# A change to a kernel

A Trainium2 kernel in Tile for eight cores. Each change is traced through the code before it is run; then its result is given, and at the end why.

## The inputs

From the reference program:

~~~python
kernel_name = 'mk_xattn_ffn_d2_seqx_r8_de5cae'
~~~

The reference program's inputs, by name, type and shape, before any split over the cores:

~~~text
x: bfloat16 [4, 512, 128]
ctx_768: bfloat16 [4, 32, 96]
L0_xattn_Wq: bfloat16 [128, 128]
L0_xattn_bq: bfloat16 [128]
L0_xattn_Wk: bfloat16 [96, 128]
L0_xattn_bk: bfloat16 [128]
L0_xattn_Wv: bfloat16 [96, 128]
L0_xattn_bv: bfloat16 [128]
L0_ffn_Wg: bfloat16 [128, 8]
L0_ffn_alpha: bfloat16 [8]
L0_ffn_ln_w: bfloat16 [8, 128]
L0_ffn_ln_b: bfloat16 [8, 128]
L0_ffn_fc1_w: bfloat16 [8, 128, 512]
L0_ffn_fc1_b: bfloat16 [8, 512]
L0_ffn_fc2_w: bfloat16 [8, 512, 128]
L0_ffn_fc2_b: bfloat16 [8, 128]
L1_xattn_Wq: bfloat16 [128, 128]
L1_xattn_bq: bfloat16 [128]
L1_xattn_Wk: bfloat16 [96, 128]
L1_xattn_bk: bfloat16 [128]
L1_xattn_Wv: bfloat16 [96, 128]
L1_xattn_bv: bfloat16 [128]
L1_xattn_Wo: bfloat16 [128, 128]
L1_xattn_bo: bfloat16 [128]
L1_ffn_rw1: bfloat16 [128, 128]
L1_ffn_rb1: bfloat16 [128]
L1_ffn_rw2: bfloat16 [128, 8]
L1_ffn_rb2: bfloat16 [8]
L1_ffn_we1: bfloat16 [8, 128, 512]
L1_ffn_be1: bfloat16 [8, 512]
L1_ffn_we2: bfloat16 [8, 512, 128]
L1_ffn_be2: bfloat16 [8, 128]
~~~

## The kernel

This version passes the check below. Parts that the changes do not touch are left out, as marked.

~~~python
import numpy as np
from concourse import mybir
F32 = mybir.dt.float32
F16 = mybir.dt.float16
BF16 = mybir.dt.bfloat16
U32 = mybir.dt.uint32
ALU = mybir.AluOpType
ACT = mybir.ActivationFunctionType
AX = mybir.AxisListType
ENG = mybir.EngineType
EPS = 1e-5
CLAMP = 10000.0
P = 128
E = 8
NH = 16
NK = 32
PE, AC, DV, PO = "PE", "ACT", "DVE", "POOL"
LAT = {PE: 200, AC: 150, DV: 130, PO: 110}
def input_shard_spec():
    return {
        "x": (("core_a", "core_b"), "hbm", None),
        "ctx_768": (("core_a", "core_b"), None, None),
    }
def _constants():
    eye = np.eye(P, dtype=np.float16)
    cen = (np.eye(P) - 1.0 / P).astype(np.float16)
    b = eye.copy()
    b[127, :] = -1.0
    b[:, 127] = 0.0
    blk = np.zeros((P, 4, P), np.float16)
    for c in range(4):
        for p in range(P):
            h = 4 * c + p // NK
            blk[p, c, 8 * h : 8 * h + 8] = 1.0
    mask = np.zeros((P, NH), np.float16)
    mask[np.arange(P), np.arange(P) // 8] = 1.0
    return (
        np.concatenate([eye, cen, b], axis=1),
        np.concatenate([blk.reshape(P, -1), mask], axis=1),
    )
class Event:
    def __init__(self, t=None):
        self.t = t
class Planner:
    def __init__(self, banks):
        self.free = {PE: 0, AC: 0, DV: 0, PO: 0}
        self.tasks = []
        self.banks = {b: 0 for b in banks}
        self.held = set()
    def add(self, gen, prio, start=0):
        self.tasks.append({"g": gen, "t": start, "p": prio, "op": None, "send": None})
    def _advance(self, task):
        while True:
            if task["op"] is None:
                try:
                    task["op"] = task["g"].send(task["send"])
                except StopIteration:
                    self.tasks.remove(task)
                    return False
                task["send"] = None
            op = task["op"]
            if op[0] == "wait":
                if op[1].t is None:
                    return False
                task["t"] = max(task["t"], op[1].t)
            elif op[0] == "set":
                op[1].t = task["t"]
            elif op[0] == "bank":
                cands = [b for b in op[1] if b not in self.held]
                if not cands:
                    return False
                b = min(cands, key=lambda k: self.banks[k])
                self.held.add(b)
                task["t"] = max(task["t"], self.banks[b])
                task["send"] = b
            elif op[0] == "rel":
                self.held.discard(op[1])
                self.banks[op[1]] = task["t"] - 60
            else:
                return True
            task["op"] = None
    def run(self):
        while self.tasks:
            moved = True
            while moved:
                moved = False
                for t in sorted(list(self.tasks), key=lambda k: k["p"]):
                    if t["op"] is None or t["op"][0] in ("wait", "bank"):
                        before = t["op"]
                        self._advance(t)
                        if t["op"] is not before:
                            moved = True
            ready = [t for t in self.tasks if t["op"] is not None and t["op"][0] in self.free]
            if not self.tasks:
                break
            assert ready, "planner is stuck"
            st = lambda t: max(t["t"], self.free[t["op"][0]])
            first = min(ready, key=lambda t: (st(t), t["p"]))
            eng = first["op"][0]
            same = [t for t in ready if t["op"][0] == eng and st(t) <= st(first) + 60]
            pick = min(same, key=lambda t: (t["p"], st(t)))
            eng, dur, fn = pick["op"]
            s = st(pick)
            fn()
            self.free[eng] = s + dur
            pick["t"] = s + dur + LAT[eng]
            pick["op"] = None
def kernel(tc, ins, outs):
    nc = tc.nc
    out = outs[0]
    ca_np, cb_np = _constants()
    ca_dram = nc.inline_tensor(ca_np, name="own_ca")
    cb_dram = nc.inline_tensor(cb_np, name="own_cb")
    iota_dram = nc.inline_tensor(np.tile(np.arange(8, dtype=np.float32), (P, 1)), name="own_iota")
    V, G, S = nc.vector, nc.gpsimd, nc.scalar
    mm = nc.tensor.matmul
    with tc.sbuf_pool(name="sb", bufs=1) as sb, tc.psum_pool(name="ps", bufs=1) as pp:
        cnt = [0]
        def tile(shape, dt, name=None):
            cnt[0] += 1
            return sb.tile(shape, dt, name=f"{name or 't'}_{cnt[0]}")
        banks = [pp.tile([P, 512], F32, name=f"bank{i}") for i in range(8)]
        FB, YB, CB = [0, 1, 2], [3, 4], [5, 6, 7]
        ALLB = CB + [3] + FB
        xin = tile([P, 2, P], BF16, "xin")
        ctx = tile([NK, 96], BF16, "ctx")
        ca = tile([P, 3 * P], F16, "ca")
        w0k = tile([96, P], BF16, "w0k")
        w0q = tile([P, P], BF16, "w0q")
        w0v = tile([96, P], BF16, "w0v")
        fw1 = tile([P, E, 512], BF16, "fw1")
        fw2 = tile([P, E, 4, P], BF16, "fw2")
        gw1 = tile([P, E, 512], BF16, "gw1")
        gw2 = tile([P, E, 4, P], BF16, "gw2")
        fb1 = tile([1, E, 512], BF16, "fb1")
        gb1 = tile([1, E, 512], BF16, "gb1")
        prow = tile([1, 8, P], BF16, "prow")
        bq = tile([P, 2], BF16, "bq")
        lnr = tile([2 * E, P], BF16, "lnr")
        warm = tile([P, 256], BF16, "warm")
        iota = tile([P, E], F32, "iota")
        alpha = tile([P, E], BF16, "alpha")
        w0g = tile([P, E], BF16, "w0g")
        fb2 = tile([E, P], BF16, "fb2")
        gb2 = tile([E, P], BF16, "gb2")
        cb = tile([P, 4 * P + NH], F16, "cb")
        w1k = tile([96, P], BF16, "w1k")
# ... lines 148 to 151 left out
        rw2 = tile([P, E], BF16, "rw2")
        sp, aq, gq = nc.sync, nc.scalar, nc.gpsimd
        row = lambda n: ins[n][:].unsqueeze(0)
        col = lambda n: ins[n][:].unsqueeze(1)
        exp2 = lambda w, a, b: ins[w][a:b].rearrange("e i f -> i e f")
        exp2b = lambda w, a, b: ins[w][a:b].rearrange("e (p c) d -> p e c d", c=4)
        sp.dma_start(out=ca[:], in_=ca_dram[:, :])
        aq.dma_start(out=ctx[:], in_=ins["ctx_768"].rearrange("b k c -> (b k) c"))
        sp.dma_start(out=w0k[:], in_=ins["L0_xattn_Wk"][:, :])
        aq.dma_start(out=xin[:], in_=ins["x"].rearrange("b (p h) d -> p (b h) d", h=2))
        gq.dma_start(out=prow[:, 0, :], in_=row("L0_xattn_bk"))
        gq.dma_start(out=bq[:, 0:1], in_=col("L0_xattn_bq"))
        sp.dma_start(out=w0q[:], in_=ins["L0_xattn_Wq"][:, :])
        aq.dma_start(out=lnr[0:E, :], in_=ins["L0_ffn_ln_w"][:, :])
        aq.dma_start(out=lnr[E : 2 * E, :], in_=ins["L0_ffn_ln_b"][:, :])
        gq.dma_start(out=prow[:, 1, :], in_=row("L0_xattn_bv"))
        gq.dma_start(out=w0g[:], in_=ins["L0_ffn_Wg"][:, :])
        sp.dma_start(out=fb1[:], in_=ins["L0_ffn_fc1_b"].rearrange("e f -> (e f)").unsqueeze(0))
        sp.dma_start(out=fw1[:, 0:2, :], in_=exp2("L0_ffn_fc1_w", 0, 2))
        aq.dma_start(out=w0v[:], in_=ins["L0_xattn_Wv"][:, :])
        for a, b in ((2, 5), (5, 8)):
            sp.dma_start(out=fw1[:, a:b, :], in_=exp2("L0_ffn_fc1_w", a, b))
        gq.dma_start(out=iota[:], in_=iota_dram[:, :])
        gq.dma_start(out=alpha[:], in_=ins["L0_ffn_alpha"][:].partition_broadcast(P))
        for a, b in ((0, 3), (3, 8)):
            sp.dma_start(out=fw2[:, a:b], in_=exp2b("L0_ffn_fc2_w", a, b))
        sp.dma_start(out=fb2[:], in_=ins["L0_ffn_fc2_b"][:, :])
        sp.dma_start(out=w1k[:], in_=ins["L1_xattn_Wk"][:, :])
        sp.dma_start(out=w1q[:], in_=ins["L1_xattn_Wq"][:, :])
        sp.dma_start(out=cb[:], in_=cb_dram[:, :])
        sp.dma_start(out=prow[:, 2, :], in_=row("L1_xattn_bk"))
        sp.dma_start(out=bq[:, 1:2], in_=col("L1_xattn_bq"))
        sp.dma_start(out=w1v[:], in_=ins["L1_xattn_Wv"][:, :])
        sp.dma_start(out=prow[:, 3, :], in_=row("L1_xattn_bv"))
        sp.dma_start(out=w1o[:], in_=ins["L1_xattn_Wo"][:, :])
        sp.dma_start(out=prow[:, 4, :], in_=row("L1_xattn_bo"))
        sp.dma_start(out=rw1[:], in_=ins["L1_ffn_rw1"][:, :])
        sp.dma_start(out=prow[:, 5, :], in_=row("L1_ffn_rb1"))
        sp.dma_start(out=rw2[:], in_=ins["L1_ffn_rw2"][:, :])
        sp.dma_start(out=prow[:, 6, 0:8], in_=row("L1_ffn_rb2"))
        sp.dma_start(out=gb1[:], in_=ins["L1_ffn_be1"].rearrange("e f -> (e f)").unsqueeze(0))
        for a, b in ((0, 4), (4, 8)):
            sp.dma_start(out=gw1[:, a:b, :], in_=exp2("L1_ffn_we1", a, b))
        for a, b in ((0, 4), (4, 8)):
            sp.dma_start(out=gw2[:, a:b], in_=exp2b("L1_ffn_we2", a, b))
        sp.dma_start(out=gb2[:], in_=ins["L1_ffn_be2"][:, :])
        ident, cmat, bmat = ca[:, 0:P], ca[:, P : 2 * P], ca[:, 2 * P : 3 * P]
        blk = cb[:, 0 : 4 * P].rearrange("p (c m) -> p c m", c=4)
        mask = cb[:, 4 * P : 4 * P + NH]
        pl = Planner(range(8))
        ev = {}
        def event(name):
            return ev.setdefault(name, Event())
        wait = lambda n: ("wait", event(n))
        done = lambda n: ("set", event(n))
        for n, t in {
            "x": 2300, "ctx": 2600, "ca": 3000, "w0k": 3300, "w0q": 3800, "w0v": 4000, "lnwb": 4300, "fw1_0": 5000,
            "fw1_1": 6200, "fw1_2": 7400, "w0g": 6000, "route": 7500, "fw2": 9000, "l1": 11500, "l1b": 13000,
            "gw1_0": 15500, "gw1_1": 17000,
        }.items():
            event(n).t = t
        ones = tile([1, P], F16, "ones")
        last = tile([1, P], F16, "last")
        ctxT = tile([96, 4, NK], BF16, "ctxT")
        k0T, w0qT = tile([P, NK], F16), tile([P, P], F16)
        a0, c0, v0 = tile([P, NK], F16), tile([P, NK], F32), tile([NK, P], F16)
        lnw, lnb = tile([P, E], F32), tile([P, E], F16)
        tmat = tile([P, E, P], F16)
        fw1f = tile([P, E, 4, P], F16, "fw1f")
        gw1f = tile([P, E, 4, P], F16, "gw1f")
        w0gf, alh = tile([P, E], F16), tile([P, E], F32)
# ... lines 223 to 235 left out
        with tc.manual_schedule(engines={ENG.PE, ENG.Activation, ENG.DVE, ENG.Pool}):
# ... lines 237 to 239 left out
            V.memset(last[:], 0.0)
            V.memset(last[:, 127:128], 1.0)
            half, mhalf = tile([P, 1], F32), tile([P, 1], F32)
            V.memset(half[:], 0.5)
            V.memset(mhalf[:], -0.5)
            for l in range(2):
                for h in range(2):
                    V.memset(xhT[l][h][:], 1.0)
            S.activation(out=dummy[:, 1:2], in_=dummy[:, 0:1], func=ACT.Exp)
            pl.free.update({AC: 2000, DV: 700, PO: 7000})
            def stats(src):
                st, mv = tile([P, 6], F32), tile([P, 2], F32)
                yield DV, 200, lambda: V.bn_stats(out=st[:], in_=src)
                yield DV, 85, lambda: V.bn_aggr(out=mv[:], in_=st[:])
                return mv
            def power(var, add, pw):
                u, r = tile([P, 1], F32), tile([P, 1], F32)
                yield DV, 70, lambda: V.tensor_scalar(out=u[:], in0=var, scalar1=add, scalar2=None, op0=ALU.add)
                yield PO, 505, lambda: G.tensor_tensor(out=r[:], in0=u[:], in1=(half if pw > 0 else mhalf)[:], op=ALU.pow)
                return r
            def transposed(src, dst, n=P, eng=DV, rhs=None, pools=CB, view=None):
                b = yield "bank", pools
                t = banks[b][0 : dst.shape[0], 0:n]
# ... lines 263 to 270 left out
            def set_k0():
                yield wait("ctx")
                yield wait("ca")
                yield from transposed(
                    ctx[:], ctxT[:], n=NK, rhs=ident[0:NK, 0:NK], pools=ALLB,
                    view=lambda t: t.unsqueeze(1).broadcast_to([96, 4, NK]),
                )
                yield done("ctxT")
                yield wait("w0k")
                b = yield "bank", ALLB
                t = banks[b][:, 0:NK]
                def f():
                    mm(t, lhsT=prow[:, 0, :], rhs=ones[:, 0:NK], start=True, stop=False)
                    mm(t, lhsT=w0k[:], rhs=ctxT[:, 0, :], start=False, stop=True)
                yield PE, 70, f
                yield DV, 100, lambda: V.tensor_scalar(out=k0T[:], in0=t, scalar1=P**-0.5, scalar2=None, op0=ALU.mult)
                yield "rel", b
                yield wait("w0qT")
                b = yield "bank", ALLB
                t = banks[b][:, 0 : 2 * NK].rearrange("p (a k) -> p a k", a=2)
                def f():
                    mm(t[:, 0, :], lhsT=w0qT[:], rhs=k0T[:], start=True, stop=True)
                    mm(t[:, 1, :], lhsT=bq[:, 0:1].broadcast_to([P, P]), rhs=k0T[:], start=True, stop=True)
                yield PE, 60, f
                yield DV, 100, lambda: V.tensor_copy(out=a0[:], in_=t[:, 0, :])
                yield done("a0")
                yield DV, 100, lambda: V.tensor_copy(out=c0[:], in_=t[:, 1, :])
                yield done("c0")
                yield "rel", b
            def set_q0():
                yield wait("w0q")
                yield from transposed(w0q[:], w0qT[:], eng=AC, rhs=cmat, pools=ALLB)
                yield done("w0qT")
            def set_v0():
                yield wait("w0v")
                yield wait("ctxT")
                b = yield "bank", ALLB
                t = banks[b][0:NK, 0:P]
                def f():
                    mm(t, lhsT=ones[:, 0:NK], rhs=prow[:, 1, :], start=True, stop=False)
                    mm(t, lhsT=ctxT[:, 0, :], rhs=w0v[:], start=False, stop=True)
                yield PE, 130, f
                yield AC, 160, lambda: S.copy(out=v0[:], in_=t)
                yield "rel", b
                yield done("v0")
            def set_fold():
                yield wait("lnwb")
                yield wait("ca")
                b = yield "bank", ALLB
                t = banks[b][:, 0 : 2 * E]
                yield PE, 30, lambda: mm(t, lhsT=lnr[:], rhs=ident[0 : 2 * E, 0 : 2 * E], start=True, stop=True)
                k = (1.0 + EPS) ** -0.5
                yield DV, 80, lambda: V.tensor_scalar(out=lnw[:], in0=t[:, 0:E], scalar1=k, scalar2=None, op0=ALU.mult)
                yield DV, 80, lambda: V.tensor_copy(out=lnb[:], in_=t[:, E : 2 * E])
                yield "rel", b
                for e in range(E):
                    yield DV, 163, lambda: V.tensor_scalar(
                        out=tmat[:, e, :], in0=bmat, scalar1=lnw[:, e : e + 1], scalar2=None, op0=ALU.mult
                    )
                yield DV, 80, lambda: V.tensor_copy(out=tmat[:, :, 127:128], in_=lnb[:].unsqueeze(2))
                yield done("tmat")
            def fold(dst, lhsT, w, bias, e, eng, after, name, pools):
                for a in after:
                    yield wait(a)
                b = yield "bank", pools
                t = banks[b][:, :]
                def f():
                    mm(t, lhsT=last[:], rhs=bias[:, e, :], start=True, stop=False)
                    mm(t, lhsT=lhsT, rhs=w[:, e, :], start=False, stop=True)
                yield PE, 520, f
                view = t.rearrange("i (p c) -> i c p", c=4)
                if eng == DV:
                    yield DV, 600, lambda: V.tensor_copy(out=dst[:, e], in_=view)
                else:
                    yield AC, 480, lambda: S.copy(out=dst[:, e], in_=view)
                yield "rel", b
                yield done(f"{name}{e}")
            def set_gate0():
                yield wait("w0g")
                b = yield "bank", ALLB
                t = banks[b][:, 0:E]
                yield PE, 30, lambda: mm(t, lhsT=bmat, rhs=w0g[:], start=True, stop=True)
                yield AC, 80, lambda: S.copy(out=w0gf[:], in_=t)
                yield "rel", b
                yield wait("route")
                yield DV, 80, lambda: V.tensor_copy(out=alh[:], in_=alpha[:])
                yield done("gate0")
            def rstd0(h):
                yield wait("x")
                mv = yield from stats(xin[:, h, :])
                ev[f"r0{h}"] = event(f"r0{h}")
                rs[h] = yield from power(mv[:, 1:2], EPS, -0.5)
                yield done(f"r0{h}")
            rs = [None, None]
            def chain0(h):
                xT = tile([P, P], F16)
                yield wait("x")
                yield wait("ca")
                yield from transposed(xin[:, h, :], xT[:], pools=ALLB, eng=AC if h else DV)
                yield wait("a0")
                b = yield "bank", ALLB
                t = banks[b][:, 0:NK]
                yield PE, 30, lambda: mm(t, lhsT=xT[:], rhs=a0[:], start=True, stop=True)
                yield wait(f"r0{h}")
                yield wait("c0")
                s, nm, e = tile([P, NK], F32), tile([P, 1], F32), tile([P, NK], F16)
                sm, ri, eT = tile([P, 1], F32), tile([P, 1], F32), tile([NK, P], F16)
                yield DV, 160, lambda: V.scalar_tensor_tensor(
                    out=s[:], in0=t, scalar=rs[h][:], in1=c0[:], op0=ALU.mult, op1=ALU.add
                )
                yield "rel", b
                yield DV, 100, lambda: V.tensor_reduce(out=nm[:], in_=s[:], axis=AX.X, op=ALU.max, negate=True)
                yield AC, 306, lambda: S.activation(
                    out=e[:], in_=s[:], func=ACT.Exp, bias=nm[:], scale=1.0, accum_out=sm[:]
                )
                yield done(f"exp0{h}")
                b = yield "bank", ALLB
                t1 = banks[b][0:NK, 0:P]
                yield PE, 65, lambda: mm(t1, lhsT=e[:], rhs=ident, start=True, stop=True)
                yield DV, 200, lambda: V.tensor_copy(out=eT[:], in_=t1)
                yield DV, 72, lambda: V.reciprocal(out=ri[:], in_=sm[:])
                yield "rel", b
                yield wait("v0")
                b = yield "bank", ALLB
                t2 = banks[b][:, 0:P]
                yield PE, 65, lambda: mm(t2, lhsT=eT[:], rhs=v0[:], start=True, stop=True)
                yield DV, 263, lambda: V.scalar_tensor_tensor(
                    out=x2[h][:], in0=t2, scalar=ri[:], in1=xin[:, h, :], op0=ALU.mult, op1=ALU.add
                )
                yield "rel", b
                mv = yield from stats(x2[h][:])
                r = yield from power(mv[:, 1:2], EPS * EPS / (1.0 + EPS), -0.5)
                pl.add(factor0(h, mv, pl_time()), 5)
                yield from normed(x2[h], mv, r, 0, h)
            def pl_time():
                return 0
            fac = [None, None]
            def factor0(h, mv, _):
                yield wait(f"xhT0{h}")
                q = yield from power(mv[:, 1:2], EPS * EPS / (1.0 + EPS), 0.5)
                r1 = yield from power(mv[:, 1:2], EPS, -0.5)
                f = tile([P, 1], F32)
                yield DV, 80, lambda: V.scalar_tensor_tensor(
                    out=f[:], in0=q[:], scalar=r1[:], in1=half[:], op0=ALU.mult, op1=ALU.mult
                )
                fac[h] = f
                yield done(f"fac{h}")
            def normed(src, mv, r, l, h):
                yield DV, 163, lambda: V.tensor_scalar(
                    out=xh[l][h][:], in0=src[:], scalar1=mv[:, 0:1], scalar2=r[:], op0=ALU.subtract, op1=ALU.mult
                )
                yield from transposed(xh[l][h][:], xhT[l][h][0:127, :], view=lambda t: t)
                yield done(f"xhT{l}{h}")
            def route(l, h):
                yield wait(f"xhT{l}{h}")
                b = yield "bank", CB
                if l == 0:
                    yield wait("gate0")
                    t = banks[b][:, 0:E]
                    yield PE, 30, lambda: mm(t, lhsT=xhT[0][h][:], rhs=w0gf[:], start=True, stop=True)
                else:
                    yield wait("rw1f")
                    t0 = banks[b][:, 0:P]
                    yield PE, 65, lambda: mm(t0, lhsT=rw1f[:], rhs=xhT[1][h][:], start=True, stop=True)
                    sT = tile([P, P], F16)
                    yield AC, 160, lambda: S.activation(out=sT[:], in_=t0, func=ACT.Silu)
                    yield "rel", b
                    b = yield "bank", CB
                    t = banks[b][:, 0:E]
                    def f():
                        mm(t, lhsT=ones[:], rhs=prow[:, 6, 0:8], start=True, stop=False)
                        mm(t, lhsT=sT[:], rhs=rw2[:], start=False, stop=True)
                    yield PE, 60, f
                mx, ix, ixf, d, th = tile([P, 8], F32), tile([P, 8], U32), tile([P, 2], F32), tile([P, 1], F32), tile([P, 1], F32)
                w, c1_, c2_, c, ch, cT = (
                    tile([P, 2], F32), tile([P, 8], F32), tile([P, 8], F32), tile([P, 8], F32), tile([P, 8], F16), tile([E, P], F16),
                )
                yield DV, 80, lambda: V.max(out=mx[:], in_=t)
                yield DV, 90, lambda: V.max_index(out=ix[:], in_max=mx[:], in_values=t)
                yield "rel", b
                yield DV, 70, lambda: V.tensor_tensor(out=d[:], in0=mx[:, 1:2], in1=mx[:, 0:1], op=ALU.subtract)
                if l == 0:
                    yield wait(f"fac{h}")
                yield AC, 190, lambda: S.activation(out=th[:], in_=d[:], func=ACT.Tanh, scale=0.5 if l else fac[h][:])
                yield DV, 70, lambda: V.tensor_copy(out=ixf[:], in_=ix[:, 0:2])
                yield DV, 70, lambda: V.tensor_scalar(out=w[:, 0:1], in0=th[:], scalar1=-0.5, scalar2=0.5, op0=ALU.mult, op1=ALU.add)
                yield DV, 70, lambda: V.tensor_scalar(out=w[:, 1:2], in0=th[:], scalar1=0.5, scalar2=0.5, op0=ALU.mult, op1=ALU.add)
                yield DV, 75, lambda: V.tensor_scalar(
                    out=c1_[:], in0=iota[:], scalar1=ixf[:, 0:1], scalar2=w[:, 0:1], op0=ALU.is_equal, op1=ALU.mult
                )
                yield DV, 75, lambda: V.tensor_scalar(
                    out=c2_[:], in0=iota[:], scalar1=ixf[:, 1:2], scalar2=w[:, 1:2], op0=ALU.is_equal, op1=ALU.mult
                )
                yield DV, 75, lambda: V.tensor_tensor(out=c[:], in0=c1_[:], in1=c2_[:], op=ALU.add)
                if l == 0:
                    ca_ = tile([P, 8], F32)
                    yield DV, 75, lambda: V.tensor_tensor(out=ca_[:], in0=c[:], in1=alh[:], op=ALU.mult)
                    c = ca_
                comb[l][h] = c
                yield done(f"comb{l}{h}")
                yield DV, 75, lambda: V.tensor_copy(out=ch[:], in_=c[:])
                b = yield "bank", CB
                t1 = banks[b][0:E, 0:P]
                yield PE, 65, lambda: mm(t1, lhsT=ch[:], rhs=ident, start=True, stop=True)
                yield AC, 160, lambda: S.copy(out=cT[:], in_=t1)
                yield "rel", b
                combT[l][h] = cT
                yield done(f"combT{l}{h}")
            def unit(l, h, e, w1f, w2, b2, func, base, outt, acc):
                yield wait(f"xhT{l}{h}")
                yield wait(f"{'fw' if l == 0 else 'gw'}{e}")
                i = h * E + e
                if i:
# ... lines 484 to 486 left out
                def f():
                    for c in range(4):
                        mm(hp[:, c, :], lhsT=w1f[:, e, c, :], rhs=xhT[l][h][:], start=True, stop=True)
# ... lines 490 to 494 left out
                if l == 0:
                    yield wait("fw2")
                if i:
                    yield wait(f"fc2_{l}_{i - 1}")
                b = yield "bank", YB
                yp = banks[b][:, 0:P]
                def f():
                    for c in range(4):
                        mm(yp, lhsT=a[:, c, :], rhs=w2[:, e, c, :], start=(c == 0), stop=(c == 3))
# ... lines 504 to 508 left out
                if e == 3:
                    yield wait(f"bias{l}{h}")
                if l and not e:
                    yield wait(f"base1{h}")
# ... lines 513 to 518 left out
                yield "rel", b
                yield done(f"acc{l}{h}{e}")
            def bias(l, h, b2, acc):
                yield wait(f"combT{l}{h}")
                yield wait(f"acc{l}{h}2")
                b = yield "bank", CB
                t = banks[b][:, 0:P]
                yield PE, 65, lambda: mm(t, lhsT=combT[l][h][:], rhs=b2[:], start=True, stop=True)
                src = acc[h]
                nxt = tile([P, P], F32)
                acc[h] = nxt[:]
                yield DV, 230, lambda: V.tensor_tensor(out=nxt[:], in0=t, in1=src, op=ALU.add)
                yield "rel", b
                yield done(f"bias{l}{h}")
            def set_k1():
                yield wait("l1")
                yield wait("ctxT")
                b = yield "bank", CB
                t = banks[b][:, 0:NK]
                def f():
                    mm(t, lhsT=prow[:, 2, :], rhs=ones[:, 0:NK], start=True, stop=False)
                    mm(t, lhsT=w1k[:], rhs=ctxT[:, 0, :], start=False, stop=True)
                yield PE, 70, f
# ... lines 542 to 565 left out
                yield "rel", b
                yield done("c1")
            def set_v1():
                yield wait("l1b")
                b = yield "bank", CB
                t = banks[b][:, 0:P]
                def f():
                    mm(t, lhsT=ones[:], rhs=prow[:, 3, :], start=True, stop=False)
                    mm(t, lhsT=ctxT[:].rearrange("p j k -> p (j k)"), rhs=w1v[:], start=False, stop=True)
                yield PE, 130, f
                yield AC, 160, lambda: S.copy(out=v1[:], in_=t)
# ... lines 577 to 583 left out
                )
                yield done("vp")
            def set_r1():
                yield wait("l1b")
                b = yield "bank", CB
                t = banks[b][:, 0:P]
                def f():
                    mm(t, lhsT=last[:], rhs=prow[:, 5, :], start=True, stop=False)
                    mm(t, lhsT=bmat, rhs=rw1[:], start=False, stop=True)
                yield PE, 130, f
                yield AC, 160, lambda: S.copy(out=rw1f[:], in_=t)
                yield "rel", b
                yield done("rw1f")
# ... lines 597 to 602 left out
            def chain1(h):
# ... lines 604 to 627 left out
                def f():
                    for c in range(4):
                        mm(zp[:, c, :], lhsT=z[:, 4 * c : 4 * c + 4, :].rearrange("p h k -> p (h k)"), rhs=ident, start=True, stop=True)
                yield PE, 260, f
                e = tile([P, 4, P], F16)
                yield wait("gelu_done")
                yield AC, 480, lambda: S.activation(out=e[:], in_=zp, func=ACT.Exp)
                yield "rel", b
                yield done(f"exp1{h}")
                yield wait("vp")
                b = yield "bank", CB
                o = banks[b][:, 0:144].rearrange("p (c w) -> p c w", c=4)
                def f():
                    for c in range(4):
                        mm(o[:, c, :], lhsT=e[:, c, :], rhs=vp[:, c, :], start=True, stop=True)
# ... lines 643 to 656 left out
                def f():
                    mm(t, lhsT=ones[:], rhs=prow[:, 4, :], start=True, stop=False)
                    mm(t, lhsT=onT[:], rhs=w1o[:], start=False, stop=True)
# ... lines 660 to 674 left out
            def tables():
                yield wait("exp00")
                yield wait("exp01")
                yield AC, 1500, lambda: S.activation(out=dummy[:, 2:3], in_=dummy[:, 0:1], func=ACT.Gelu_apprx_tanh)
                yield done("gelu_on")
                yield wait(f"fc2_0_{2 * E - 1}")
                yield AC, 1500, lambda: S.activation(out=dummy[:, 3:4], in_=dummy[:, 0:1], func=ACT.Exp)
                yield done("gelu_done")
                yield wait("exp10")
                yield wait("exp11")
                yield AC, 1500, lambda: S.activation(out=dummy[:, 4:5], in_=dummy[:, 0:1], func=ACT.Silu)
                yield done("silu_on")
            acc0, acc1 = {}, {}
            def ffn_layer(l, h):
                args = (
                    (fw1f, fw2, fb2, ACT.Gelu_apprx_tanh, lambda: x2[h][:], x3[h][:], acc0)
                    if l == 0
                    else (gw1f, gw2, gb2, ACT.Silu, lambda: base1[h][:], res[:, h, :], acc1)
                )
                return args
            def start_ffn(l, h):
                yield wait("gelu_on" if l == 0 else "silu_on")
                yield wait(f"xhT{l}{h}")
                pl.add(route(l, h), 3)
                for e in range(E):
                    pl.add(unit(l, h, e, *ffn_layer(l, h)), 10 + 2 * h + 0.1 * e)
                pl.add(bias(l, h, fb2 if l == 0 else gb2, acc0 if l == 0 else acc1), 4)
            def warmer():
                for _ in range(32):
                    yield PE, 213 - LAT[PE], lambda: mm(banks[4][:, 0:256], lhsT=warm[:, 0:P], rhs=warm[:], start=True, stop=True)
            pl.add(tables(), 0)
            pl.add(warmer(), 90, 400)
            pl.add(set_k0(), 1)
            pl.add(set_q0(), 1)
            pl.add(set_v0(), 2)
            for h in range(2):
                pl.add(rstd0(h), 2 + h)
                pl.add(chain0(h), 2 + h)
            pl.add(set_fold(), 6)
            pl.add(set_gate0(), 7)
            for e in range(E):
                pl.add(
                    fold(
                        fw1f, tmat[:, e, :], fw1, fb1, e, DV if e in (3, 6) else AC,
                        ["tmat", "fw1_0" if e < 2 else "fw1_1" if e < 5 else "fw1_2"], "fw", FB,
                    ),
                    8 + e * 0.1,
                )
# ... lines 723 to 730 left out
            for e in range(E):
                pl.add(
                    fold(
                        gw1f, bmat, gw1, gb1, e, DV if e % 3 == 1 else AC,
                        ["fc2_0_12", "gw1_0" if e < 4 else "gw1_1"], "gw", FB,
                    ),
                    25 + e * 0.1,
                )
            pl.run()
        every = tile([P, 8, 2, P], BF16, "every")
        with tc.collective(replica_groups=[list(range(8))], shared_outs=[every[:]], sems=1) as cc:
# ... lines 742 to 745 left out
~~~

## The check

Each version is built for the chip and then run in the instruction-level simulator with its race detector on. The run must end, and the outputs must be finite and agree with the reference within bounds. A version can fail by a data race, a semaphore race, a deadlock, NaN or inf, wrong values, a read of memory that it has not written, or a refusal by the build. The simulator fills memory that was never written with NaN and refuses most reads of bytes that still belong to an earlier tile. Tile gives a tile its slot at its first write; tiles of one tag take their slots in the order in which the code first writes them, while other ready work may be reordered; a deadlock over slots is found when the kernel is built.

## Change 1, to the kernel above

~~~diff
--- before.py
+++ after.py
@@ -56,51 +56,53 @@
                     task["op"] = task["g"].send(task["send"])
                 except StopIteration:
                     self.tasks.remove(task)
-                    return False
+                    return
                 task["send"] = None
             op = task["op"]
             if op[0] == "wait":
                 if op[1].t is None:
-                    return False
+                    return
                 task["t"] = max(task["t"], op[1].t)
             elif op[0] == "set":
-                op[1].t = task["t"]
-            elif op[0] == "bank":
-                cands = [b for b in op[1] if b not in self.held]
-                if not cands:
-                    return False
-                b = min(cands, key=lambda k: self.banks[k])
-                self.held.add(b)
-                task["t"] = max(task["t"], self.banks[b])
-                task["send"] = b
+                op[1].t = task["t"] + (op[2] if len(op) > 2 else 0)
             elif op[0] == "rel":
                 self.held.discard(op[1])
                 self.banks[op[1]] = task["t"] - 60
             else:
-                return True
+                return
             task["op"] = None
+    def _bank(self, task):
+        free = [b for b in task["op"][1] if b not in self.held]
+        return min(free, key=lambda k: self.banks[k]) if free else None
     def run(self):
-        while self.tasks:
-            moved = True
-            while moved:
-                moved = False
+        while True:
+            before = None
+            while before != (len(self.tasks), [t["op"] for t in self.tasks]):
+                before = (len(self.tasks), [t["op"] for t in self.tasks])
                 for t in sorted(list(self.tasks), key=lambda k: k["p"]):
-                    if t["op"] is None or t["op"][0] in ("wait", "bank"):
-                        before = t["op"]
-                        self._advance(t)
-                        if t["op"] is not before:
-                            moved = True
-            ready = [t for t in self.tasks if t["op"] is not None and t["op"][0] in self.free]
+                    self._advance(t)
             if not self.tasks:
-                break
+                return
+            ready = []
+            for t in self.tasks:
+                if t["op"][0] in self.free:
+                    ready.append((max(t["t"], self.free[t["op"][0]]), t["p"], t))
+                elif t["op"][0] == "bank":
+                    b = self._bank(t)
+                    if b is not None:
+                        ready.append((max(t["t"], self.banks[b]), t["p"], t))
             assert ready, "planner is stuck"
-            st = lambda t: max(t["t"], self.free[t["op"][0]])
-            first = min(ready, key=lambda t: (st(t), t["p"]))
-            eng = first["op"][0]
-            same = [t for t in ready if t["op"][0] == eng and st(t) <= st(first) + 60]
-            pick = min(same, key=lambda t: (t["p"], st(t)))
+            first = min(ready, key=lambda r: r[:2])
+            if first[2]["op"][0] == "bank":
+                t = first[2]
+                b = self._bank(t)
+                self.held.add(b)
+                t["t"], t["send"], t["op"] = first[0], b, None
+                continue
+            eng = first[2]["op"][0]
+            same = [r for r in ready if r[2]["op"][0] == eng and r[0] <= first[0] + 60]
+            s, _, pick = min(same, key=lambda r: (r[1], r[0]))
             eng, dur, fn = pick["op"]
-            s = st(pick)
             fn()
             self.free[eng] = s + dur
             pick["t"] = s + dur + LAT[eng]
@@ -111,7 +113,7 @@
     ca_np, cb_np = _constants()
     ca_dram = nc.inline_tensor(ca_np, name="own_ca")
     cb_dram = nc.inline_tensor(cb_np, name="own_cb")
-    iota_dram = nc.inline_tensor(np.tile(np.arange(8, dtype=np.float32), (P, 1)), name="own_iota")
+    iota_dram = nc.inline_tensor(np.tile(np.arange(8, dtype=np.uint32), (P, 1)), name="own_iota")
     V, G, S = nc.vector, nc.gpsimd, nc.scalar
     mm = nc.tensor.matmul
     with tc.sbuf_pool(name="sb", bufs=1) as sb, tc.psum_pool(name="ps", bufs=1) as pp:
@@ -138,7 +140,8 @@
         bq = tile([P, 2], BF16, "bq")
         lnr = tile([2 * E, P], BF16, "lnr")
         warm = tile([P, 256], BF16, "warm")
-        iota = tile([P, E], F32, "iota")
+        iota = tile([P, E], U32, "iota")
+        half8 = tile([P, E], F32, "half8")
         alpha = tile([P, E], BF16, "alpha")
         w0g = tile([P, E], BF16, "w0g")
         fb2 = tile([E, P], BF16, "fb2")
@@ -163,38 +166,43 @@
         gq.dma_start(out=bq[:, 0:1], in_=col("L0_xattn_bq"))
         sp.dma_start(out=w0q[:], in_=ins["L0_xattn_Wq"][:, :])
         aq.dma_start(out=lnr[0:E, :], in_=ins["L0_ffn_ln_w"][:, :])
+        sp.dma_start(out=fw1[:, 0:2, :], in_=exp2("L0_ffn_fc1_w", 0, 2))
         aq.dma_start(out=lnr[E : 2 * E, :], in_=ins["L0_ffn_ln_b"][:, :])
         gq.dma_start(out=prow[:, 1, :], in_=row("L0_xattn_bv"))
-        gq.dma_start(out=w0g[:], in_=ins["L0_ffn_Wg"][:, :])
-        sp.dma_start(out=fb1[:], in_=ins["L0_ffn_fc1_b"].rearrange("e f -> (e f)").unsqueeze(0))
-        sp.dma_start(out=fw1[:, 0:2, :], in_=exp2("L0_ffn_fc1_w", 0, 2))
+        gq.dma_start(out=fb1[:], in_=ins["L0_ffn_fc1_b"].rearrange("e f -> (e f)").unsqueeze(0))
+        sp.dma_start(out=fw1[:, 2:5, :], in_=exp2("L0_ffn_fc1_w", 2, 5))
         aq.dma_start(out=w0v[:], in_=ins["L0_xattn_Wv"][:, :])
-        for a, b in ((2, 5), (5, 8)):
-            sp.dma_start(out=fw1[:, a:b, :], in_=exp2("L0_ffn_fc1_w", a, b))
-        gq.dma_start(out=iota[:], in_=iota_dram[:, :])
-        gq.dma_start(out=alpha[:], in_=ins["L0_ffn_alpha"][:].partition_broadcast(P))
+        sp.dma_start(out=fw1[:, 5:8, :], in_=exp2("L0_ffn_fc1_w", 5, 8))
         for a, b in ((0, 3), (3, 8)):
             sp.dma_start(out=fw2[:, a:b], in_=exp2b("L0_ffn_fc2_w", a, b))
-        sp.dma_start(out=fb2[:], in_=ins["L0_ffn_fc2_b"][:, :])
         sp.dma_start(out=w1k[:], in_=ins["L1_xattn_Wk"][:, :])
         sp.dma_start(out=w1q[:], in_=ins["L1_xattn_Wq"][:, :])
         sp.dma_start(out=cb[:], in_=cb_dram[:, :])
-        sp.dma_start(out=prow[:, 2, :], in_=row("L1_xattn_bk"))
-        sp.dma_start(out=bq[:, 1:2], in_=col("L1_xattn_bq"))
         sp.dma_start(out=w1v[:], in_=ins["L1_xattn_Wv"][:, :])
-        sp.dma_start(out=prow[:, 3, :], in_=row("L1_xattn_bv"))
         sp.dma_start(out=w1o[:], in_=ins["L1_xattn_Wo"][:, :])
-        sp.dma_start(out=prow[:, 4, :], in_=row("L1_xattn_bo"))
         sp.dma_start(out=rw1[:], in_=ins["L1_ffn_rw1"][:, :])
-        sp.dma_start(out=prow[:, 5, :], in_=row("L1_ffn_rb1"))
-        sp.dma_start(out=rw2[:], in_=ins["L1_ffn_rw2"][:, :])
-        sp.dma_start(out=prow[:, 6, 0:8], in_=row("L1_ffn_rb2"))
-        sp.dma_start(out=gb1[:], in_=ins["L1_ffn_be1"].rearrange("e f -> (e f)").unsqueeze(0))
         for a, b in ((0, 4), (4, 8)):
             sp.dma_start(out=gw1[:, a:b, :], in_=exp2("L1_ffn_we1", a, b))
         for a, b in ((0, 4), (4, 8)):
             sp.dma_start(out=gw2[:, a:b], in_=exp2b("L1_ffn_we2", a, b))
-        sp.dma_start(out=gb2[:], in_=ins["L1_ffn_be2"][:, :])
+        def small_loads():
+            for name, dst, src in (
+                ("w0g", w0g[:], ins["L0_ffn_Wg"][:, :]),
+                ("iota", iota[:], iota_dram[:, :]),
+                ("alpha", alpha[:], ins["L0_ffn_alpha"][:].partition_broadcast(P)),
+                ("fb2", fb2[:], ins["L0_ffn_fc2_b"][:, :]),
+                ("bk1", prow[:, 2, :], row("L1_xattn_bk")),
+                ("bq1", bq[:, 1:2], col("L1_xattn_bq")),
+                ("bv1", prow[:, 3, :], row("L1_xattn_bv")),
+                ("rb1", prow[:, 5, :], row("L1_ffn_rb1")),
+                ("bo1", prow[:, 4, :], row("L1_xattn_bo")),
+                ("gb1", gb1[:], ins["L1_ffn_be1"].rearrange("e f -> (e f)").unsqueeze(0)),
+                ("rw2", rw2[:], ins["L1_ffn_rw2"][:, :]),
+                ("rb2", prow[:, 6, 0:8], row("L1_ffn_rb2")),
+                ("gb2", gb2[:], ins["L1_ffn_be2"][:, :]),
+            ):
+                yield PO, 530, lambda: gq.dma_start(out=dst, in_=src)
+                yield "set", event(name), 1900
         ident, cmat, bmat = ca[:, 0:P], ca[:, P : 2 * P], ca[:, 2 * P : 3 * P]
         blk = cb[:, 0 : 4 * P].rearrange("p (c m) -> p c m", c=4)
         mask = cb[:, 4 * P : 4 * P + NH]
@@ -205,9 +213,9 @@
         wait = lambda n: ("wait", event(n))
         done = lambda n: ("set", event(n))
         for n, t in {
-            "x": 2300, "ctx": 2600, "ca": 3000, "w0k": 3300, "w0q": 3800, "w0v": 4000, "lnwb": 4300, "fw1_0": 5000,
-            "fw1_1": 6200, "fw1_2": 7400, "w0g": 6000, "route": 7500, "fw2": 9000, "l1": 11500, "l1b": 13000,
-            "gw1_0": 15500, "gw1_1": 17000,
+            "ca": 2500, "ctx": 2700, "w0k": 3100, "x": 3500, "w0q": 3900, "bq": 4300, "lnwb": 4700, "bv": 4800,
+            "fw1_0": 5400, "w0v": 6000, "fw1_1": 6800, "fw1_2": 8000, "fw2": 9300, "l1": 12000,
+            "l1b": 12500, "gw1_0": 14200, "gw1_1": 15800,
         }.items():
             event(n).t = t
         ones = tile([1, P], F16, "ones")
@@ -242,11 +250,12 @@
             half, mhalf = tile([P, 1], F32), tile([P, 1], F32)
             V.memset(half[:], 0.5)
             V.memset(mhalf[:], -0.5)
+            V.memset(half8[:], 0.5)
             for l in range(2):
                 for h in range(2):
                     V.memset(xhT[l][h][:], 1.0)
             S.activation(out=dummy[:, 1:2], in_=dummy[:, 0:1], func=ACT.Exp)
-            pl.free.update({AC: 2000, DV: 700, PO: 7000})
+            pl.free.update({AC: 2600, DV: 700, PO: 3900, PE: 500})
             def stats(src):
                 st, mv = tile([P, 6], F32), tile([P, 2], F32)
                 yield DV, 200, lambda: V.bn_stats(out=st[:], in_=src)
@@ -286,6 +295,7 @@
                 yield DV, 100, lambda: V.tensor_scalar(out=k0T[:], in0=t, scalar1=P**-0.5, scalar2=None, op0=ALU.mult)
                 yield "rel", b
                 yield wait("w0qT")
+                yield wait("bq")
                 b = yield "bank", ALLB
                 t = banks[b][:, 0 : 2 * NK].rearrange("p (a k) -> p a k", a=2)
                 def f():
@@ -303,6 +313,7 @@
                 yield done("w0qT")
             def set_v0():
                 yield wait("w0v")
+                yield wait("bv")
                 yield wait("ctxT")
                 b = yield "bank", ALLB
                 t = banks[b][0:NK, 0:P]
@@ -321,23 +332,30 @@
                 yield PE, 30, lambda: mm(t, lhsT=lnr[:], rhs=ident[0 : 2 * E, 0 : 2 * E], start=True, stop=True)
                 k = (1.0 + EPS) ** -0.5
                 yield DV, 80, lambda: V.tensor_scalar(out=lnw[:], in0=t[:, 0:E], scalar1=k, scalar2=None, op0=ALU.mult)
+                yield done("lnw")
                 yield DV, 80, lambda: V.tensor_copy(out=lnb[:], in_=t[:, E : 2 * E])
                 yield "rel", b
-                for e in range(E):
+                yield done("lnb")
+            def set_tmat(e):
+                yield wait("lnw")
+                if e in (1, 3, 4, 6):
+                    yield AC, 300, lambda: S.activation(
+                        out=tmat[:, e, :], in_=bmat, func=ACT.Copy, scale=lnw[:, e : e + 1]
+                    )
+                else:
                     yield DV, 163, lambda: V.tensor_scalar(
                         out=tmat[:, e, :], in0=bmat, scalar1=lnw[:, e : e + 1], scalar2=None, op0=ALU.mult
                     )
-                yield DV, 80, lambda: V.tensor_copy(out=tmat[:, :, 127:128], in_=lnb[:].unsqueeze(2))
-                yield done("tmat")
+                yield wait("lnb")
+                yield PO, 100, lambda: G.tensor_copy(out=tmat[:, e, 127:128], in_=lnb[:, e : e + 1])
+                yield done(f"tmat{e}")
             def fold(dst, lhsT, w, bias, e, eng, after, name, pools):
                 for a in after:
                     yield wait(a)
                 b = yield "bank", pools
                 t = banks[b][:, :]
-                def f():
-                    mm(t, lhsT=last[:], rhs=bias[:, e, :], start=True, stop=False)
-                    mm(t, lhsT=lhsT, rhs=w[:, e, :], start=False, stop=True)
-                yield PE, 520, f
+                yield PE, 250 - LAT[PE], lambda: mm(t, lhsT=last[:], rhs=bias[:, e, :], start=True, stop=False)
+                yield PE, 250, lambda: mm(t, lhsT=lhsT, rhs=w[:, e, :], start=False, stop=True)
                 view = t.rearrange("i (p c) -> i c p", c=4)
                 if eng == DV:
                     yield DV, 600, lambda: V.tensor_copy(out=dst[:, e], in_=view)
@@ -352,8 +370,8 @@
                 yield PE, 30, lambda: mm(t, lhsT=bmat, rhs=w0g[:], start=True, stop=True)
                 yield AC, 80, lambda: S.copy(out=w0gf[:], in_=t)
                 yield "rel", b
-                yield wait("route")
-                yield DV, 80, lambda: V.tensor_copy(out=alh[:], in_=alpha[:])
+                yield wait("alpha")
+                yield DV, 80, lambda: V.tensor_scalar(out=alh[:], in0=alpha[:], scalar1=0.5, scalar2=None, op0=ALU.mult)
                 yield done("gate0")
             def rstd0(h):
                 yield wait("x")
@@ -400,13 +418,10 @@
                 yield "rel", b
                 mv = yield from stats(x2[h][:])
                 r = yield from power(mv[:, 1:2], EPS * EPS / (1.0 + EPS), -0.5)
-                pl.add(factor0(h, mv, pl_time()), 5)
+                pl.add(factor0(h, mv, 0), 5, pl.free[PO])
                 yield from normed(x2[h], mv, r, 0, h)
-            def pl_time():
-                return 0
             fac = [None, None]
             def factor0(h, mv, _):
-                yield wait(f"xhT0{h}")
                 q = yield from power(mv[:, 1:2], EPS * EPS / (1.0 + EPS), 0.5)
                 r1 = yield from power(mv[:, 1:2], EPS, -0.5)
                 f = tile([P, 1], F32)
@@ -423,13 +438,16 @@
                 yield done(f"xhT{l}{h}")
             def route(l, h):
                 yield wait(f"xhT{l}{h}")
-                b = yield "bank", CB
                 if l == 0:
                     yield wait("gate0")
+                    b = yield "bank", CB
                     t = banks[b][:, 0:E]
                     yield PE, 30, lambda: mm(t, lhsT=xhT[0][h][:], rhs=w0gf[:], start=True, stop=True)
                 else:
                     yield wait("rw1f")
+                    yield wait("rw2")
+                    yield wait("rb2")
+                    b = yield "bank", CB
                     t0 = banks[b][:, 0:P]
                     yield PE, 65, lambda: mm(t0, lhsT=rw1f[:], rhs=xhT[1][h][:], start=True, stop=True)
                     sT = tile([P, P], F16)
@@ -441,31 +459,31 @@
                         mm(t, lhsT=ones[:], rhs=prow[:, 6, 0:8], start=True, stop=False)
                         mm(t, lhsT=sT[:], rhs=rw2[:], start=False, stop=True)
                     yield PE, 60, f
-                mx, ix, ixf, d, th = tile([P, 8], F32), tile([P, 8], U32), tile([P, 2], F32), tile([P, 1], F32), tile([P, 1], F32)
-                w, c1_, c2_, c, ch, cT = (
-                    tile([P, 2], F32), tile([P, 8], F32), tile([P, 8], F32), tile([P, 8], F32), tile([P, 8], F16), tile([E, P], F16),
-                )
+                mx, ix, d, th = tile([P, 8], F32), tile([P, 8], U32), tile([P, 1], F32), tile([P, 1], F32)
+                o12, oa, n, u = tile([P, 2, 8], F32), tile([P, 2, 8], F32), tile([P, 8], F32), tile([P, 8], F32)
+                c, ch, cT = tile([P, 8], F32), tile([P, 8], F16), tile([E, P], F16)
                 yield DV, 80, lambda: V.max(out=mx[:], in_=t)
-                yield DV, 90, lambda: V.max_index(out=ix[:], in_max=mx[:], in_values=t)
-                yield "rel", b
                 yield DV, 70, lambda: V.tensor_tensor(out=d[:], in0=mx[:, 1:2], in1=mx[:, 0:1], op=ALU.subtract)
+                yield DV, 80, lambda: V.max_index(out=ix[:], in_max=mx[:], in_values=t)
+                yield "rel", b
                 if l == 0:
                     yield wait(f"fac{h}")
                 yield AC, 190, lambda: S.activation(out=th[:], in_=d[:], func=ACT.Tanh, scale=0.5 if l else fac[h][:])
-                yield DV, 70, lambda: V.tensor_copy(out=ixf[:], in_=ix[:, 0:2])
-                yield DV, 70, lambda: V.tensor_scalar(out=w[:, 0:1], in0=th[:], scalar1=-0.5, scalar2=0.5, op0=ALU.mult, op1=ALU.add)
-                yield DV, 70, lambda: V.tensor_scalar(out=w[:, 1:2], in0=th[:], scalar1=0.5, scalar2=0.5, op0=ALU.mult, op1=ALU.add)
-                yield DV, 75, lambda: V.tensor_scalar(
-                    out=c1_[:], in0=iota[:], scalar1=ixf[:, 0:1], scalar2=w[:, 0:1], op0=ALU.is_equal, op1=ALU.mult
-                )
-                yield DV, 75, lambda: V.tensor_scalar(
-                    out=c2_[:], in0=iota[:], scalar1=ixf[:, 1:2], scalar2=w[:, 1:2], op0=ALU.is_equal, op1=ALU.mult
-                )
-                yield DV, 75, lambda: V.tensor_tensor(out=c[:], in0=c1_[:], in1=c2_[:], op=ALU.add)
-                if l == 0:
-                    ca_ = tile([P, 8], F32)
-                    yield DV, 75, lambda: V.tensor_tensor(out=ca_[:], in0=c[:], in1=alh[:], op=ALU.mult)
-                    c = ca_
+                yield wait("iota")
+                yield DV, 85, lambda: V.tensor_tensor(
+                    out=o12[:],
+                    in0=iota[:].unsqueeze(1).broadcast_to([P, 2, 8]),
+                    in1=ix[:, 0:2].unsqueeze(2).broadcast_to([P, 2, 8]),
+                    op=ALU.is_equal,
+                )
+                yield DV, 85, lambda: V.tensor_tensor(
+                    out=oa[:], in0=o12[:], in1=(half8 if l else alh)[:].unsqueeze(1).broadcast_to([P, 2, 8]), op=ALU.mult
+                )
+                yield DV, 75, lambda: V.tensor_tensor(out=n[:], in0=oa[:, 1, :], in1=oa[:, 0, :], op=ALU.subtract)
+                yield DV, 75, lambda: V.tensor_tensor(out=u[:], in0=oa[:, 1, :], in1=oa[:, 0, :], op=ALU.add)
+                yield DV, 140, lambda: V.scalar_tensor_tensor(
+                    out=c[:], in0=n[:], scalar=th[:], in1=u[:], op0=ALU.mult, op1=ALU.add
+                )
                 comb[l][h] = c
                 yield done(f"comb{l}{h}")
                 yield DV, 75, lambda: V.tensor_copy(out=ch[:], in_=c[:])
@@ -520,6 +538,7 @@
                 yield done(f"acc{l}{h}{e}")
             def bias(l, h, b2, acc):
                 yield wait(f"combT{l}{h}")
+                yield wait("gb2" if l else "fb2")
                 yield wait(f"acc{l}{h}2")
                 b = yield "bank", CB
                 t = banks[b][:, 0:P]
@@ -532,6 +551,8 @@
                 yield done(f"bias{l}{h}")
             def set_k1():
                 yield wait("l1")
+                yield wait("bk1")
+                yield wait("bq1")
                 yield wait("ctxT")
                 b = yield "bank", CB
                 t = banks[b][:, 0:NK]
@@ -567,6 +588,7 @@
                 yield done("c1")
             def set_v1():
                 yield wait("l1b")
+                yield wait("bv1")
                 b = yield "bank", CB
                 t = banks[b][:, 0:P]
                 def f():
@@ -585,6 +607,7 @@
                 yield done("vp")
             def set_r1():
                 yield wait("l1b")
+                yield wait("rb1")
                 b = yield "bank", CB
                 t = banks[b][:, 0:P]
                 def f():
@@ -635,6 +658,7 @@
                 yield "rel", b
                 yield done(f"exp1{h}")
                 yield wait("vp")
+                yield wait("bo1")
                 b = yield "bank", CB
                 o = banks[b][:, 0:144].rearrange("p (c w) -> p c w", c=4)
                 def f():
@@ -700,8 +724,10 @@
                     pl.add(unit(l, h, e, *ffn_layer(l, h)), 10 + 2 * h + 0.1 * e)
                 pl.add(bias(l, h, fb2 if l == 0 else gb2, acc0 if l == 0 else acc1), 4)
             def warmer():
-                for _ in range(32):
-                    yield PE, 213 - LAT[PE], lambda: mm(banks[4][:, 0:256], lhsT=warm[:, 0:P], rhs=warm[:], start=True, stop=True)
+                for i in range(60):
+                    if pl.free[PE] > 8600:
+                        return
+                    yield PE, (213 if pl.free[PE] < 5100 else 110) - LAT[PE], lambda: mm(banks[4][:, 0:256], lhsT=warm[:, 0:P], rhs=warm[:], start=True, stop=True)
             pl.add(tables(), 0)
             pl.add(warmer(), 90, 400)
             pl.add(set_k0(), 1)
@@ -712,11 +738,13 @@
                 pl.add(chain0(h), 2 + h)
             pl.add(set_fold(), 6)
             pl.add(set_gate0(), 7)
+            pl.add(small_loads(), 30)
             for e in range(E):
+                pl.add(set_tmat(e), 6 + 0.1 * e)
                 pl.add(
                     fold(
                         fw1f, tmat[:, e, :], fw1, fb1, e, DV if e in (3, 6) else AC,
-                        ["tmat", "fw1_0" if e < 2 else "fw1_1" if e < 5 else "fw1_2"], "fw", FB,
+                        [f"tmat{e}", "fw1_0" if e < 2 else "fw1_1" if e < 5 else "fw1_2"], "fw", FB,
                     ),
                     8 + e * 0.1,
                 )
@@ -732,7 +760,7 @@
                 pl.add(
                     fold(
                         gw1f, bmat, gw1, gb1, e, DV if e % 3 == 1 else AC,
-                        ["fc2_0_12", "gw1_0" if e < 4 else "gw1_1"], "gw", FB,
+                        ["gb1", "fc2_0_12", "gw1_0" if e < 4 else "gw1_1"], "gw", FB,
                     ),
                     25 + e * 0.1,
                 )
~~~

### Trace

1. The hunks, in order.
 - `_advance` and `run`: bank grants move from `_advance` to a timed choice in `run`; `set` takes an optional offset.
 - `iota` becomes U32; `half8` [128, 8] F32 is new.
 - DMA queues: `fb1` moves to the Pool queue, and thirteen small loads move into a planner task `small_loads`.
 - Event table: new times; "route" and "w0g" leave, "bq" and "bv" enter.
 - `half8` memset; `pl.free` changed.
 - `set_k0`, `set_v0`: added waits.
 - `set_fold` is split; `set_tmat(e)` writes `tmat[:, e, :]` on ACT or DVE and column 127 on Pool.
 - `fold`: its two matmuls become two planner ops.
 - `set_gate0`: `alh` is now alpha times 0.5.
 - `factor0` loses a wait; `route` takes banks later and builds `c` differently.
 - Waits for `fb2`, `gb2`, `bk1`, `bq1`, `bv1`, `rb1`, `bo1`, `gb1`.
 - `warmer`: 60 trips at most, on bank 4.

2. Can the new fixed-point loop leave a task with `op` None, so that `t["op"][0]` fails? It compares the length and ops before and after a pass. An equal pair with a None inside needs one task to finish while exactly one is added in its place. `chain0` adds `factor0` but goes on into `normed`. `start_ffn` adds a route, eight units and a bias, ten in all, and then ends, so the length rises by nine. Neither meets the condition. A granted bank sets `op` to None and `continue`s into another pass.

3. Can two tasks hold one bank? `_bank` lists only banks not in `held`, and `self.held.add(b)` precedes the `continue`. The value travels in `t["send"]`. One grant per trip, then everything is recomputed, so no stale candidate is granted.

4. Can the planner get stuck on banks? Each new wait has to be placed against held banks. `route` for l = 0 waits "gate0" before its bank; for l = 1 it waits "rw1f", "rw2", "rb2" before. "fac" and "iota" come after `yield "rel", b`. `bias` waits "fb2"/"gb2" before its CB bank. `set_gate0` releases before "alpha". `chain1` waits "bo1" between a release and a bank request. `fold` waits all of `after` first. `chain0` still holds one bank while waiting "r0h" and "c0"; with both halves that is 2 of the 7 banks of ALLB, and `set_k0` can use another. No circle appears on the printed lines; parts of `chain1`, `set_k1`, `set_v1`, `unit` and `transposed` are left out.

5. Is any small load traced after its reader? A read traced before its DMA would meet memory that was never written. The pairs are:
 - `w0g`: `set_gate0` waits "w0g".
 - `alpha`: "alpha" before the `alh` op.
 - `iota`: "iota" before the `is_equal`.
 - `fb2`, `gb2`: in `bias`.
 - `prow` 2 and `bq` column 1: "bk1", "bq1" at the head of `set_k1`.
 - `prow` 3, 5, 4: "bv1", "rb1", "bo1".
 - `gb1`: first entry in the list of the second folds.
 - `rw2`, `prow` 6: in `route`.

 The event is set by the yield after the DMA op, so only after `fn()` has emitted it. The lambda reads loop variables `dst` and `src`, but `fn()` runs while the generator is suspended on that row: first trip `w0g`, seventh `bv1`, last `gb2`, each its own. "w0g" left the table, so it starts unset.

6. Are removed or renamed events still awaited? The printed `wait("route")` became `wait("alpha")`. "tmat" became `tmat{e}`, set by each `set_tmat`. "lnw" and "lnb" are set in `set_fold`. "bq" and "bv" are in the table, and their DMAs are traced before the planner.

7. Is `tmat` fully and correctly written? For e = 0, DVE writes all 128 columns from `bmat` times `lnw`; column 127 of `bmat` is 0. Pool then writes `tmat[:, 0, 127:128]` from `lnb[:, 0:1]`. For e = 3, ACT writes with `func=ACT.Copy, scale=lnw[:, 3:4]`; e = 7 is DVE. Scale as a [128, 1] pointer is stated by the Trainium skill (ScalarE: Activation LUTs), and copy is in every table set. The Pool operands are both SBUF. The overlap of column 127 is write after write within one generator, and Tile derives that semaphore; the old content was the same.

8. Does splitting `fold` break accumulation? After the bias matmul with start=True, other matmuls may be issued before the second. The Trainium skill (PSUM) says the first matmul clears bits of its own 2 KiB bank only. The fold's bank is in `held`, and the warmer writes bank 4, outside FB = [0, 1, 2]. The bits survive.

9. Can the warmer overwrite bank 4 between a unit's fc2 and its read? Nothing reserves bank 4 for the warmer; ALLB lacks 4, and YB = [3, 4] is requested in `unit` after "fw2" at 9300. Early trips step 213. From 5100 the duration is 110 − 200 = −90, so a start at s leaves `free` at s − 90 and the next time at s + 110. Another trip is made only when s − 90 is at most 8600, so the last pending time is at most 8800. It is picked before work starting over 60 later; delay past 9300 would need PE filled without gaps by better-priority work for 500 planned ns. At that stage ACT evacuation (480 per fold) and gelus set the pace, against about 300 of PE per fold. Trips: about 22 to 5100, then 110 apart, at most 60. This is unlikely, though not excluded by a held bank.

10. Are the new combination values right? Old: top weight 0.5 − 0.5·th, second 0.5 + 0.5·th, times alpha for layer 0. New: `oa` is the one-hot times 0.5 or alpha/2; `n` is second minus top, `u` the sum, and `n*th + u` gives top·0.5(1 − th) + second·0.5(1 + th). The same. Shapes: `iota` broadcast [128, 2, 8] against `ix[:, 0:2]` broadcast [128, 2, 8], both U32. The Trainium skill (VectorE) says integers convert to fp32, exact below 2^24; indices 0 to 7 compare exactly. All inputs start at partition 0. `half8` is memset before the planner.

11. Does `factor0` without its wait read early? `mv` is written by `bn_aggr` traced before `pl.add`. `route` still waits "fac". Space: each route adds some hundred bytes per partition, against weights of 8 KiB each; small.

12. No printed line yields a fault. The riskiest new access is the unreserved warmer on bank 4, closed in practice by `if pl.free[PE] > 8600` against "fw2" at 9300. Next is the late DMA placement, closed by the added waits. The forecast is a pass.

Verdict before the run: it passes the check (chance of passing: 79 in 100).

### Result

The version passed the check.

## Why change 1 passed

A near version read memory that it had not written, or went out of bounds:

~~~text
concourse.bass_interp.WorkerFailure: Worker process crashed during simulation: 1 (exit code 1), 2 (exit code 1), 3 (exit code 1), 4 (exit code 1), 5 (exit code 1), 6 (exit code 1), 7 (exit code 1), 8 (exit code 1)
Worker 1 raised RuntimeError: Attempt to read data for sbuf tensor prow_13_120 (id: 18) accessed memory that's uninitialized
(The other workers' errors are in this exception's `raised`, and on stderr.)
~~~

From that version to this one (the hunks that bear on the fault; one other is left out):

~~~diff
--- before.py
+++ after.py
@@ -185,20 +187,21 @@
             sp.dma_start(out=gw2[:, a:b], in_=exp2b("L1_ffn_we2", a, b))
         def small_loads():
-            for dst, src in (
-                (w0g[:], ins["L0_ffn_Wg"][:, :]),
-                (iota[:], iota_dram[:, :]),
-                (alpha[:], ins["L0_ffn_alpha"][:].partition_broadcast(P)),
-                (fb2[:], ins["L0_ffn_fc2_b"][:, :]),
-                (prow[:, 2, :], row("L1_xattn_bk")),
-                (bq[:, 1:2], col("L1_xattn_bq")),
-                (prow[:, 3, :], row("L1_xattn_bv")),
-                (prow[:, 5, :], row("L1_ffn_rb1")),
-                (prow[:, 4, :], row("L1_xattn_bo")),
-                (gb1[:], ins["L1_ffn_be1"].rearrange("e f -> (e f)").unsqueeze(0)),
-                (rw2[:], ins["L1_ffn_rw2"][:, :]),
-                (prow[:, 6, 0:8], row("L1_ffn_rb2")),
-                (gb2[:], ins["L1_ffn_be2"][:, :]),
+            for name, dst, src in (
+                ("w0g", w0g[:], ins["L0_ffn_Wg"][:, :]),
+                ("iota", iota[:], iota_dram[:, :]),
+                ("alpha", alpha[:], ins["L0_ffn_alpha"][:].partition_broadcast(P)),
+                ("fb2", fb2[:], ins["L0_ffn_fc2_b"][:, :]),
+                ("bk1", prow[:, 2, :], row("L1_xattn_bk")),
+                ("bq1", bq[:, 1:2], col("L1_xattn_bq")),
+                ("bv1", prow[:, 3, :], row("L1_xattn_bv")),
+                ("rb1", prow[:, 5, :], row("L1_ffn_rb1")),
+                ("bo1", prow[:, 4, :], row("L1_xattn_bo")),
+                ("gb1", gb1[:], ins["L1_ffn_be1"].rearrange("e f -> (e f)").unsqueeze(0)),
+                ("rw2", rw2[:], ins["L1_ffn_rw2"][:, :]),
+                ("rb2", prow[:, 6, 0:8], row("L1_ffn_rb2")),
+                ("gb2", gb2[:], ins["L1_ffn_be2"][:, :]),
             ):
                 yield PO, 530, lambda: gq.dma_start(out=dst, in_=src)
+                yield "set", event(name), 1900
         ident, cmat, bmat = ca[:, 0:P], ca[:, P : 2 * P], ca[:, 2 * P : 3 * P]
         blk = cb[:, 0 : 4 * P].rearrange("p (c m) -> p c m", c=4)
@@ -212,5 +215,5 @@
         for n, t in {
             "ca": 2500, "ctx": 2700, "w0k": 3100, "x": 3500, "w0q": 3900, "bq": 4300, "lnwb": 4700, "bv": 4800,
-            "fw1_0": 5400, "w0v": 6000, "fw1_1": 6800, "w0g": 7000, "fw1_2": 8000, "route": 8500, "fw2": 9300, "l1": 12000,
+            "fw1_0": 5400, "w0v": 6000, "fw1_1": 6800, "fw1_2": 8000, "fw2": 9300, "l1": 12000,
             "l1b": 12500, "gw1_0": 14200, "gw1_1": 15800,
         }.items():
@@ -368,5 +371,5 @@
                 yield AC, 80, lambda: S.copy(out=w0gf[:], in_=t)
                 yield "rel", b
-                yield wait("route")
+                yield wait("alpha")
                 yield DV, 80, lambda: V.tensor_scalar(out=alh[:], in0=alpha[:], scalar1=0.5, scalar2=None, op0=ALU.mult)
                 yield done("gate0")
@@ -436,11 +439,14 @@
             def route(l, h):
                 yield wait(f"xhT{l}{h}")
-                b = yield "bank", CB
                 if l == 0:
                     yield wait("gate0")
+                    b = yield "bank", CB
                     t = banks[b][:, 0:E]
                     yield PE, 30, lambda: mm(t, lhsT=xhT[0][h][:], rhs=w0gf[:], start=True, stop=True)
                 else:
                     yield wait("rw1f")
+                    yield wait("rw2")
+                    yield wait("rb2")
+                    b = yield "bank", CB
                     t0 = banks[b][:, 0:P]
                     yield PE, 65, lambda: mm(t0, lhsT=rw1f[:], rhs=xhT[1][h][:], start=True, stop=True)
@@ -464,4 +470,5 @@
                     yield wait(f"fac{h}")
                 yield AC, 190, lambda: S.activation(out=th[:], in_=d[:], func=ACT.Tanh, scale=0.5 if l else fac[h][:])
+                yield wait("iota")
                 yield DV, 85, lambda: V.tensor_tensor(
                     out=o12[:],
@@ -532,4 +539,5 @@
             def bias(l, h, b2, acc):
                 yield wait(f"combT{l}{h}")
+                yield wait("gb2" if l else "fb2")
                 yield wait(f"acc{l}{h}2")
                 b = yield "bank", CB
@@ -544,4 +552,6 @@
             def set_k1():
                 yield wait("l1")
+                yield wait("bk1")
+                yield wait("bq1")
                 yield wait("ctxT")
                 b = yield "bank", CB
@@ -579,4 +589,5 @@
             def set_v1():
                 yield wait("l1b")
+                yield wait("bv1")
                 b = yield "bank", CB
                 t = banks[b][:, 0:P]
@@ -597,4 +608,5 @@
             def set_r1():
                 yield wait("l1b")
+                yield wait("rb1")
                 b = yield "bank", CB
                 t = banks[b][:, 0:P]
@@ -647,4 +659,5 @@
                 yield done(f"exp1{h}")
                 yield wait("vp")
+                yield wait("bo1")
                 b = yield "bank", CB
                 o = banks[b][:, 0:144].rearrange("p (c w) -> p c w", c=4)
@@ -748,5 +761,5 @@
                     fold(
                         gw1f, bmat, gw1, gb1, e, DV if e % 3 == 1 else AC,
-                        ["fc2_0_12", "gw1_0" if e < 4 else "gw1_1"], "gw", FB,
+                        ["gb1", "fc2_0_12", "gw1_0" if e < 4 else "gw1_1"], "gw", FB,
                     ),
                     25 + e * 0.1,
~~~

The change moves thirteen small loads out of the straight-line DMA list into the planner task `small_loads`, of low priority 30, so each load is traced only when the planner picks it. A reader picked earlier would be traced before its writer, and a dependency tracker that goes by traced order then has no write for that read to wait on. The place most exposed is `prow`, whose rows 2 to 6 are loaded late.

What keeps it right is the pair `yield PO, 530, lambda: gq.dma_start(out=dst, in_=src)` and `yield "set", event(name), 1900`: the event stays unset until the DMA has been emitted, and readers hold on `yield wait("bk1")`, `yield wait("bv1")`, `yield wait("rb1")`, `yield wait("bo1")`, `yield wait("rb2")`.

The near version had the same late loads but neither the named events nor these waits; `set_k1`, for instance, waited only on "l1", a fixed time in the table, and on "ctxT", which does not concern `prow`. Its run stopped with "sbuf tensor prow_13_120 ... accessed memory that's uninitialized". The message does not name the row or the reader; rows 0 and 1 are loaded before the planner runs, so by elimination it was one of the late rows. That the planner could trace a reader before its load follows from the code, and the refusal of unwritten memory from the check.

On a chip. No chip run of this version is shown, and a pass in the simulator leaves that open.

The trace in hindsight. The forecast was right. Step 5 decided it: it pairs every late load with its wait and notes that the event is set only after `fn()` has emitted the DMA; the near run's message on `prow` bears that out.

Step 9: "110 − 200 = −90", the limit 8600 and the last pending time 8800 recount correctly, and so do about 22 trips to 5100. Its claim that PE would not stay filled past 9300 is an estimate; the pass shows no harm in this build, without showing the planned times. Step 4 rested partly on left-out lines; the pass settles that the planner did not stick. Step 10's weights and step 2's count of ten added tasks, net nine, recount correctly.

To carry over. When loads move from straight-line code into a planner that chooses the traced order, check for each destination that an event set after the DMA's emission is awaited by every reader, since a fixed planned time does not ensure that the write is traced first.
